# A change to a kernel

A Trainium2 kernel in raw Bass. Each change is traced through the code before it is run; then its result is given, and at the end why.

## The inputs

From the reference program:

~~~python
kernel_name = 'mk_prb_d4_jaxref_r8_578ae8'
~~~

The reference program's inputs, by name, type and shape:

~~~text
L0_attn_x: float32 [8, 512, 128]
L0_attn_Wq: float32 [128, 128]
L0_attn_bq: float32 [128]
L0_attn_Wk: float32 [128, 128]
L0_attn_bk: float32 [128]
L0_attn_Wv: float32 [128, 128]
L0_attn_bv: float32 [128]
L0_attn_temperature: float32 [16, 1, 1]
L0_ffn_w_gate: int32 [384, 128]
L0_ffn_w_up: int32 [384, 128]
L0_ffn_w_down: int32 [128, 384]
L1_attn_Wq: float32 [128, 128]
L1_attn_bq: float32 [128]
L1_attn_Wk: float32 [128, 128]
L1_attn_bk: float32 [128]
L1_attn_Wv: float32 [128, 128]
L1_attn_bv: float32 [128]
L1_attn_Wo: float32 [128, 128]
L1_attn_bo: float32 [128]
L1_ffn_r1_w: float32 [64, 134]
L1_ffn_r1_b: float32 [64]
L1_ffn_r2_w: float32 [32, 64]
L1_ffn_w_up: float32 [32, 512, 128]
L1_ffn_w_down: float32 [32, 128, 256]
L1_ffn_a_up: float32 [16, 256, 128]
L1_ffn_a_down: float32 [16, 128, 128]
L2_attn_Wq: float32 [128, 128]
L2_attn_Wk: float32 [128, 128]
L2_attn_Wv: float32 [128, 128]
L2_attn_Wm1: float32 [32, 128]
L2_attn_bm1: float32 [32]
L2_attn_Wm2: float32 [16, 32]
L2_attn_bm2: float32 [16]
L2_attn_Wproj: float32 [128, 128]
L2_attn_Wfc: float32 [512, 128]
L2_attn_Wcp: float32 [128, 512]
L2_ffn_w_g: float32 [8, 128]
L2_ffn_c_fc: float32 [8, 128, 512]
L2_ffn_c_proj: float32 [8, 512, 128]
L3_attn_Wq: float32 [128, 128]
L3_attn_Wk: float32 [128, 128]
L3_attn_Wv: float32 [128, 128]
L3_attn_Wb: float32 [128, 4]
L3_attn_conv_q_w: float32 [128, 4]
L3_attn_conv_k_w: float32 [128, 4]
L3_attn_conv_v_w: float32 [128, 4]
L3_attn_ms_w3: float32 [128, 3]
L3_attn_ms_w15: float32 [128, 15]
L3_attn_ms_w31: float32 [128, 31]
L3_attn_kernel_mix_w: float32 [96, 32]
L3_attn_channel_mixer_w: float32 [128, 128]
L3_attn_fusion_w1: float32 [140, 256]
L3_attn_fusion_b1: float32 [256]
L3_attn_fusion_w2: float32 [256, 12]
L3_attn_fusion_b2: float32 [12]
L3_attn_o_norm_w: float32 [32]
L3_attn_Wo: float32 [128, 128]
L3_ffn_v_first: float32 [4, 256, 128]
L3_ffn_capital_shares: float32 [3]
L3_ffn_ln1_w: float32 [128]
L3_ffn_ln1_b: float32 [128]
L3_ffn_ln2_w: float32 [128]
L3_ffn_ln2_b: float32 [128]
L3_ffn_Wr: float32 [128, 128]
L3_ffn_Wv: float32 [128, 128]
L3_ffn_Wo: float32 [128, 128]
L3_ffn_Ws: float32 [128, 128]
L3_ffn_K_rwkv: float32 [2, 128, 512]
L3_ffn_V_rwkv: float32 [2, 512, 128]
L3_ffn_conf_rwkv: float32 [2, 128]
L3_ffn_W1: float32 [128, 128]
L3_ffn_W2: float32 [128, 128]
L3_ffn_W3: float32 [128, 128]
L3_ffn_conf_trans: float32 [128]
L3_ffn_w_diff: float32 [128]
L3_ffn_W_aff: float32 [128, 3]
L3_ffn_W_bridge: float32 [128, 128]
~~~

## The kernel

This version passes the check below. Parts that the changes do not touch are left out, as marked.

~~~python
import itertools
from contextlib import ExitStack
import numpy as np
import concourse.bass as bass
from concourse import mybir
F32 = mybir.dt.float32
I32 = mybir.dt.int32
U32 = mybir.dt.uint32
BF16 = mybir.dt.bfloat16
F16 = mybir.dt.float16
ALU = mybir.AluOpType
ACT = mybir.ActivationFunctionType
AX = mybir.AxisListType
NB, T, C = 8, 512, 128
R = T // 128
# ... lines 16 to 18 left out
EPS = 1e-5
# ... lines 20 to 22 left out
    def sb(self, name, shape, dt=F32):
        return self.ctx.enter_context(self.nc.sbuf_tensor(name, shape, dt))
    def ps(self, name, shape, dt=F32):
        return self.ctx.enter_context(self.nc.psum_tensor(name, shape, dt))
    def sem(self, name):
        self.sems.append(self.nc.alloc_semaphore(name))
        return self.sems[-1]
# ... lines 30 to 38 left out
def layer_norm(nc, g, tag, src, dst, dst_T, scale=1.0, bias=None, by_row=False, ahead=None, again=False):
# ... lines 40 to 42 left out
        stats = g.stats
        var, std, rstd = (k.sb(f"ln{tag}_{n}", [128, NB * R // 2, 2]) for n in ("var", "std", "rstd"))
        ps = k.ps(f"ln{tag}_ps", [128, 3, T])
        var_ready, std_ready, rstd_ready, xn_ready, last_ready, turned, copied = (g.sem(f"ln{tag}_{n}") for n in (
            "var_ready", "std_ready", "rstd_ready", "xn_ready", "last_ready", "turned", "copied"))
        def normalise(eng, b, r):
            n, s = divmod(b * R + r, 2)
            return eng.tensor_scalar(dst[:, b, r], src[:, b, r], stats[:, n, s, 1:2], rstd[:, n, s:s + 1],
                                     ALU.subtract, ALU.mult)
# ... lines 52 to 54 left out
                def _(sp):
                    ahead(sp)
# ... lines 57 to 76 left out
            def _(pool):
                pool.wait_ge(rstd_ready, 1)
                for b in range(NB):
                    normalise(pool, b, R - 1).then_inc(last_ready, 1)
# ... lines 81 to 155 left out
def attention0(nc, g, w, zeros, empty, beside):
    ctx = ExitStack()
    with ctx:
# ... lines 159 to 188 left out
            var, std, rstd = (k1.sb(f"ln0_{n}", [128, NB * R // 2, 2]) for n in ("var", "std", "rstd"))
# ... lines 190 to 262 left out
                    def normalise(b, rows):
                        for r in range(rows):
                            n, s = divmod(b * R + r, 2)
                            m = v.tensor_scalar(g.XN[:, b, r], g.X[:, b, r], stats[:, n, s, 1:2], rstd[:, n, s:s + 1],
                                                ALU.subtract, ALU.mult)
                        m.then_inc(S["xn_ready"], 1)
# ... lines 269 to 324 left out
                    def taken(b):
                        a.wait_ge(S["turned"], b + 1)
                        a.activation(g.XT[:, b], ps_t[b % 2][:], ACT.Identity).then_inc(S["copied"], 1)
# ... lines 328 to 366 left out
        NE = 16
# ... lines 368 to 371 left out
        S = {n: g.sem(f"a0_{n}") for n in (
            "scores_ready", "max_ready", "exp_ready", "scale_ready", "used", "added",
            "k_made", "k_read", "v_made", "kv_ready", "q_made", "q_read", "parts_ready", "spilled")}
# ... lines 375 to 388 left out
        with nc.Block(no_gpsimd_drain=True) as block:
# ... lines 390 to 465 left out
            def _(a):
                def body(b, s, has_prev):
                    for u in range(NU):
# ... lines 469 to 476 left out
                        for x in range(2):
                            m = a.activation(E[:, u % NE, x], bank(b, u)[:, x], ACT.Exp,
                                             bias=nmax[:, rd % 2, r1, x, q:q + 1], accum_out=Z[:, rd % 2, r1, x, q:q + 1])
# ... lines 480 to 482 left out
            def _(pe):
# ... lines 484 to 496 left out
                def outputs(b, s, rd, part):
                    i, rr = divmod(rd, 2)
                    r1, half = divmod(part, 2)
# ... lines 500 to 569 left out
        S = {n: g.sem(f"f0_{n}") for n in ("weights", "gu", "sig", "h", "out", "added")}
        with nc.Block(no_gpsimd_drain=True) as block:
            @block.sync
            def _(sp):
                ahead(sp)
            @block.gpsimd
            def _(pool):
                for b in range(XSLOTS, NB):
                    pool.wait_ge(S["gu"], (b - XSLOTS + 1) * NH)
                    split_x(pool, g, b, rest[:])
# ... lines 580 to 656 left out
    S = {n: g.sem(f"a1p_{n}") for n in ("projected", "evicted", "v_done", "v_read", "mixed", "rotated", "rested", "cast")}
# ... lines 658 to 725 left out
def attention_rows1(nc, k, w, rows_q, rows_k, v_rows):
    KR = HD * TERMS
    A = {"bo": k.sb("a1_bo", [128, C]), "Wo": k.sb("a1_Wo", [128, 2, C]),
         "Qh": k.sb("a1_Qh", [128, 2, 8, T], BF16), "Kh": k.sb("a1_Kh", [128, 2, 8, T], BF16),
         "Vb": k.sb("a1_V", [128, 2, R, C]),
         "loaded": nc.alloc_semaphore("a1_loaded"), "ones": nc.alloc_semaphore("a1_ones"),
         "v_loaded": [nc.alloc_semaphore(f"a1_v_loaded{s}") for s in range(2)],
         "rows": [[nc.alloc_semaphore(f"a1_rows{s}{hf}") for hf in range(2)] for s in range(2)]}
# ... lines 734 to 760 left out
def attend1(nc, g, A, P, batches, move, ahead, Y, got, weight):
    SCALE = float(1.0 / np.sqrt(HD))
    KR = HD * TERMS
    max_rows, V1, nmax, maxT, max_rest, max_parts, OZ, rZ, rZw, S = (P[n] for n in (
        "max_rows", "V1", "nmax", "maxT", "max_rest", "max_parts", "OZ", "rZ", "rZw", "sems"))
# ... lines 766 to 771 left out
    with ctx:
        k = Core(nc, ctx)
        NE = 8
# ... lines 775 to 805 left out
        def unit(u):
            i, r2 = divmod(u, 8)
            r, q = divmod(r2, 2)
            return i, r, q
        with nc.Block(no_gpsimd_drain=True) as block:
# ... lines 811 to 909 left out
            def _(v):
# ... lines 911 to 919 left out
                def turned(m):
# ... lines 921 to 1009 left out
            def _(pe):
                pe.wait_ge(A["loaded"], 2 * 16)
# ... lines 1012 to 1034 left out
                NP, W = 2, 256
# ... lines 1036 to 1053 left out
                def project(b, rows, out):
                    if rows.start == 0:
                        pe.wait_ge(S["slot_read"], slot_of["spread", 2 * b + 2, 0] + 1)
# ... lines 1057 to 1061 left out
                def turn(m):
# ... lines 1063 to 1075 left out
                def spread(m):
# ... lines 1077 to 1112 left out
                if ends:
# ... lines 1114 to 1117 left out
                    project(NB - 1, slice(0, 4), slot_bank(n)[:, 0]).then_inc(S["slot_made"], 1)
def top_two(v, P, hits, tops, rev, eq, rest, q):
# ... lines 1120 to 1123 left out
    for n in range(2):
# ... lines 1125 to 1134 left out
        if n == 0:
            v.scalar_tensor_tensor(rest, hits[0], -1e30, P, ALU.mult, ALU.add)
# ... lines 1137 to 1156 left out
def turn_rows(nc, g, tag, src, dst, E, beside=None):
    ctx = ExitStack()
    with ctx:
        k = Core(nc, ctx)
        ps = [k.ps(f"{tag}_turned{i}", [E, T]) for i in range(3)]
        turned, read_a, read_v = (g.sem(f"{tag}_{n}") for n in ("turned", "read_a", "read_v"))
        def spread(b):
            return (dst[:, b].rearrange("e (p r) -> e p r", r=R), ps[b % 3][:].rearrange("e (r p) -> e p r", r=R))
        with nc.Block(no_gpsimd_drain=True) as block:
            @block.tensor
            def _(pe):
                for b in range(NB):
                    if b >= 3:
                        pe.wait_ge(read_v if b % 2 == 0 else read_a, (b - 3) // 2 + 1)
                    for r in range(R):
                        m = pe.transpose(ps[b % 3][:, r * 128:(r + 1) * 128], src[:, b, r], g.ident[:])
                    m.then_inc(turned, 1)
            @block.scalar
            def _(a):
                for b in range(0, NB, 2):
                    a.wait_ge(turned, b + 1)
                    out, in_ = spread(b)
                    a.copy(out, in_).then_inc(read_a, 1)
            @block.vector
            def _(v):
                for b in range(1, NB, 2):
                    v.wait_ge(turned, b + 1)
                    out, in_ = spread(b)
                    v.tensor_copy(out, in_).then_inc(read_v, 1)
            if beside:
                @block.gpsimd
                def _(pool):
                    beside(pool)
def route1(nc, g, w, tops, idx_put, idx_get, ahead, A, weights, weights_loaded, rows):
    NE, CAP = 32, int(1.25 * NTOK / 32)
    NS = NE * CAP
    HALF = CAP // 2
    ctx = ExitStack()
    with ctx:
        k = Core(nc, ctx)
        NT = NB * R
        P = k.sb("f1_P", [128, NT, NE])
        hits = [k.sb(f"f1_hit{n}", [128, NT, NE]) for n in range(2)]
        slot = k.sb("f1_slot", [128, 2, NT])
        rev = k.sb("f1_rev", [128, NE])
        q, q2 = k.sb("f1_q", [128, NT]), k.sb("f1_q2", [128, 2, NT])
        xn = g.XN[:].rearrange("p b r c -> p (b r) c")
        def bc(t, shape):
            return t.unsqueeze(2).broadcast_to(shape)
        c1 = ExitStack()
# ... lines 1207 to 1318 stand in the diff
            "product", "evict", "cast", "mix", "rotate", "remain", "add_v", "spill", "landed"))
        EARLY = 9
        c2 = ExitStack()
        with c2:
            k2 = Core(nc, c2)
            eq, rest = k2.sb("f1_eq", SH), k2.sb("f1_rest", SH)
            sum4, sum2 = k2.sb("f1_sum4", [128, NT, 4]), k2.sb("f1_sum2", [128, NT, 2])
            sub, ex = g.sem("f1_sub"), g.sem("f1_ex")
            with nc.Block(no_gpsimd_drain=True) as block:
                @block.vector
                def _(v):
                    v.tensor_reduce(q[:], P[:], AX.X, ALU.max)
                    v.drain()
                    v.tensor_tensor(P[:], P[:], bc(q[:], SH), ALU.subtract).then_inc(sub, 1)
                    v.wait_ge(ex, 1)
                    v.tensor_reduce(sum4[:], P[:].rearrange("p t (n l) -> p t l n", l=4), AX.X, ALU.add)
# ... lines 1335 to 1339 left out
                    v.reciprocal(tops[0][:], q[:])
# ... lines 1341 to 1343 left out
                    v.tensor_tensor(P[:], P[:], bc(tops[0][:], SH), ALU.mult)
                    v.drain()
                    top_two(v, P[:], [h[:] for h in hits], [t[:] for t in tops], rev[:], eq[:], rest[:], q[:])
                    v.tensor_tensor(eq[:], hits[0][:], hits[1][:], ALU.add)
                    v.drain()
                    v.tensor_tensor(P[:], P[:], eq[:], ALU.mult)
                    v.tensor_tensor(slot[:, 0], tops[0][:], tops[1][:], ALU.add)
                    v.drain()
                    v.reciprocal(q[:], slot[:, 0])
# ... lines 1353 to 1356 left out
                def _(a):
                    a.wait_ge(sub, 1)
                    a.activation(P[:], P[:], ACT.Exp).then_inc(ex, 1)
# ... lines 1360 to 1366 left out
                def _(pool):
                    pool.wait_ge(weights_loaded, 4 * 16)
                    mix(pool, 0, 0)
                    mix(pool, 0, 1)
                    rotate(pool, 0)
                @block.tensor
                def _(pe):
                    pe.wait_ge(weights_loaded, 4 * 16)
                    for n in range(EARLY):
                        product(pe, n)
                @block.sync
                def _(sp):
                    A["constants"](sp)
        c3 = ExitStack()
        with c3:
# ... lines 1382 to 1390 left out
            turn_rows(nc, g, "f1_score", P[:].rearrange("p (b r) e -> p b r e", r=R), ST, NE, second_mix)
# ... lines 1392 to 1398 left out
            sums = k3.sb("f1_sums", [128, NB, NE])
# ... lines 1400 to 1411 left out
            S = {n: g.sem(f"f1_{n}") for n in ("spread", "count_ready", "folded", "cand_ready", "cand_turned", "above_ready",
# ... lines 1413 to 1416 left out
            with nc.Block(no_gpsimd_drain=True) as block:
                @block.sync
                def _(sp):
                    for p in range(NQ):
                        sp.dma_start(SQ[32 * p:32 * p + 32], ST[:, 2 * p:2 * p + 2].rearrange("e b t -> e (b t)")
                                     ).then_inc(S["spread"], 16)
                    for t, n in ((fold, "fold"), (less, "L2_less"), (base, "L1_base_row")):
                        sp.dma_start(t[:], w[n]).then_inc(S["spread"], 16)
# ... lines 1425 to 1461 left out
                def _(v):
# ... lines 1463 to 1466 left out
                    v.wait_ge(S["spread"], 7 * 16)
# ... lines 1468 to 1492 left out
                    v.tensor_copy(sum_above[:], sums[:]).then_inc(S["above_ready"], 1)
# ... lines 1494 to 1500 left out
                    v.tensor_copy(sum_equal[:], sums[:]).then_inc(S["equal_ready"], 1)
# ... lines 1502 to 1526 left out
                def _(pe):
                    pe.wait_ge(S["spread"], 7 * 16)
# ... lines 1529 to 1569 left out
def expert_weights1(nc, g, k, w):
    E = {"up": k.sb("f1_up", [C, NL1, 4, 128]), "down": k.sb("f1_down", [128, NL1, 2, C]),
         "aup": k.sb("f1_aup", [C, NL1 // 2, 2, 128]), "adown": k.sb("f1_adown", [128, NL1 // 2, 1, C]),
         "up_loaded": [nc.alloc_semaphore(f"f1e_up_loaded{i}") for i in range(NL1)],
         "down_loaded": [nc.alloc_semaphore(f"f1e_down_loaded{i}") for i in range(NL1)],
         "adapter": [nc.alloc_semaphore(f"f1e_adapter{i}") for i in range(NL1 // 2)],
         "xe": k.sb("f1_xe", [NTOK // 64 * 5 // 4, NL1, 2, C]),
         "rows_loaded": [nc.alloc_semaphore(f"f1e_rows_loaded{i}") for i in range(NL1)]}
# ... lines 1578 to 1591 left out
        rows = g.slots1.rearrange("(e p two) c -> e p two c", p=NTOK // 64 * 5 // 4, two=2)
# ... lines 1593 to 1597 left out
def experts1(nc, g, E, ye, stored):
    NE, CAP = 32, int(1.25 * NTOK / 32)
# ... lines 1600 to 1602 left out
    with ctx:
# ... lines 1604 to 1609 left out
        ps_x = k.ps("f1_ps_x", [C, 2, 512])
# ... lines 1611 to 1613 left out
        S = {n: g.sem(f"f1e_{n}") for n in ("x_turned", "xT_ready", "gu_done", "sg_ready", "h_ready", "y_done", "y_ready")}
        with nc.Block(no_gpsimd_drain=True) as block:
# ... lines 1616 to 1628 left out
            def _(pe):
                def turn(e):
                    pe.wait_ge(rows_loaded[e % NL], (e // NL + 1) * 16)
                    if e >= 2:
                        pe.wait_ge(S["xT_ready"], e - 1)
                    for h in range(2):
                        m = pe.transpose(ps_x[:, e % 2, h * HALF:(h + 1) * HALF], xe[:, e % NL, h], g.ident[0:HALF, 0:HALF])
                    m.then_inc(S["x_turned"], 1)
# ... lines 1637 to 1669 left out
            def _(v):
                def turned(e):
                    v.wait_ge(S["x_turned"], e + 1)
                    v.tensor_copy(xT[:, e % 2], ps_x[:, e % 2, 0:CAP]).then_inc(S["xT_ready"], 1)
                def hidden(e):
# ... lines 1675 to 1683 left out
                    v.tensor_scalar(hd[:, s, 2], hd[:, s, 2], 0.05, None, ALU.mult).then_inc(S["h_ready"], 1)
# ... lines 1685 to 1708 left out
            def _(pool):
                out_rows = g.outs1.rearrange("(e p two) c -> e p two c", p=HALF, two=2)
                for e in range(NE):
                    pool.wait_ge(S["y_ready"], e + 1)
                    pool.dma_start(out_rows[e], ye[:, e % NL]).then_inc(stored[e % NL], 16)
def layer1(nc, g, w):
    ctx = ExitStack()
    with ctx:
# ... lines 1717 to 1731 left out
        P = attention_state1(nc, k)
# ... lines 1733 to 1778 left out
def route2(nc, g, w, tops, idx_put, mix, consts, loaded, scatter_first):
    NE, CAP = 8, int(1.25 * NTOK * 2 / 8)
    NT = NB * R
# ... lines 1782 to 1784 left out
    with ctx:
# ... lines 1786 to 1792 left out
        wg, rev, base, less = consts
# ... lines 1794 to 1799 left out
        ps_h = [k.ps(f"a2_ps_h{i}", [32, T]) for i in range(2)]
        ps_x = [k.ps(f"a2_ps_x{i}", [C, T]) for i in range(4)]
        ps_p = k.ps("f2_ps_p", [128, NB, R, KE])
        S = {n: g.sem(f"f2_{n}") for n in ("scores_done", "scores_read", "scores_turned", "logits_ready",
                                           "hits_ready", "counted", "put_ready", "gap_ready", "exp_ready", "nbm2_ready",
                                           "hid_done", "hid_ready", "made", "taken")}
        with nc.Block(no_gpsimd_drain=True) as block:
            @block.gpsimd
            def _(pool):
                pool.wait_ge(S["put_ready"], 1)
                scatter_first(pool)
            @block.tensor
            def _(pe):
# ... lines 1813 to 1837 left out
                def hidden(b):
                    if b >= 2:
                        pe.wait_ge(S["hid_ready"], b - 1)
                    pe.matmul(ps_h[b % 2][:], mix["Wm1"][:], g.XT[:, b], start=True, stop=True).then_inc(S["hid_done"], 1)
# ... lines 1842 to 1920 left out
            def _(a):
                def hidden(b):
                    a.wait_ge(S["hid_done"], b + 1)
                    a.activation(hid[:, b % 2], ps_h[b % 2][:], ACT.Relu, bias=mix["bm1"][:]).then_inc(S["hid_ready"], 1)
# ... lines 1925 to 1946 left out
def experts_and_scan2(nc, g, w, mix, yT, first, bufs, weights_at, put, ahead, stored):
    NE, CAP = 8, int(1.25 * NTOK * 2 / 8)
# ... lines 1949 to 1953 left out
    NT = len(ORDER)
# ... lines 1955 to 1960 left out
    with ctx:
# ... lines 1962 to 1971 left out
        ps_x, ps_y = k.ps("f2_ps_x", [128, T]), k.ps("f2_ps_y", [128, T])
        ps_h = k.ps("f2_ps_h", [128, NF, TS])
        S = {n: g.sem(f"f2m_{n}") for n in ("x_turned", "xT_ready", "h_done", "r_ready", "h_ready", "y_done", "y_ready",
                                            "gated", "k_spread", "v_spread", "expanded", "k_read", "kv_done", "scanned",
                                            "state_ready", "picked", "sum_read", "q_spread", "row_ready")}
        xl = [g.sem(f"f2m_x_loaded{i}") for i in range(2)]
        in_rows = g.slots2.rearrange("(n p two) c -> n p (two c)", p=128, two=2)
        with nc.Block(no_gpsimd_drain=True) as block:
# ... lines 1980 to 2013 left out
            def _(pe):
                def spread(ps, name, sel, i, turn):
# ... lines 2016 to 2044 left out
                def turn(t):
# ... lines 2046 to 2094 left out
                def copy(i):
                    if i < ALL:
                        a.wait_ge(S["k_spread"], i + 1)
                        if i >= 3:
                            a.wait_ge(S["kv_done"], i - 2)
                        a.copy(gk_e[:, i % 3], ps_k[:]).then_inc(S["k_read"], 1)
# ... lines 2101 to 2104 left out
                def hidden(t):
                    a.wait_ge(S["h_done"], t + 1)
                    if t >= 2:
                        a.wait_ge(S["y_done"], t - 1)
                    rows = hr[:, t % 2]
                    a.activation(rows, ps_h[:], ACT.Relu).then_inc(S["r_ready"], 1)
                    a.drain()
                    a.activation(rows, rows, ACT.Square).then_inc(S["h_ready"], 1)
# ... lines 2113 to 2176 left out
    NT = len(ORDER)
# ... lines 2178 to 2191 left out
        S = {n: g.sem(f"{tag}_{n}") for n in ("k_spread", "v_spread", "expanded", "k_read", "kv_done", "scanned", "state_ready", "picked",
                                           "y_read")}
        with nc.Block(no_gpsimd_drain=True) as block:
            @block.sync
            def _(sp):
                ahead(sp)
# ... lines 2198 to 2247 left out
                def copy(i):
                    a.wait_ge(S["k_spread"], i + 1)
                    if i >= 3:
                        a.wait_ge(S["kv_done"], i - 2)
                    a.copy(gk_e[:, i % 3], ps_k[:]).then_inc(S["k_read"], 1)
# ... lines 2253 to 2288 left out
            def _(pool):
                for i in range(ALL):
                    if i:
                        pool.wait_ge(S["scanned"], i)
                    beside(pool, i)
# ... lines 2294 to 2307 left out
        S = {n: g.sem(f"a2m_{n}") for n in ("y_done", "w_done", "w_ready", "sq_ready", "y_added", "f_done",
                                            "f_read", "h_ready", "m_steps", "m_done", "m_added")}
        with nc.Block(no_gpsimd_drain=True) as block:
            @block.sync
            def _(sp):
                for s in stored:
                    sp.wait_ge(s, 20 * 32)
                rows = g.outs2.rearrange("(n b p r) c -> n b p (r c)", n=2, b=NB, r=R)
                for b in range(NB):
                    for n in range(2):
                        sp.dma_start(Y[:, n, b * R:(b + 1) * R].rearrange("p r c -> p (r c)"), rows[n, b]
                                     ).then_inc(got[b], 16)
# ... lines 2320 to 2362 left out
                def taken(b):
                    a.wait_ge(S["y_done"], b + 1)
                    if b >= 2:
                        a.wait_ge(S["y_added"], b - 1)
                    a.activation(sq[:, b % 2].rearrange("p r c -> p (r c)"), ps_y[b % 2][:], ACT.Square
                                 ).then_inc(S["sq_ready"], 1)
# ... lines 2369 to 2517 left out
            var, std, rstd = (km.sb(f"ln3_{n}", [128, 2, NS, 2]) for n in ("var", "std", "rstd"))
# ... lines 2519 to 2526 left out
            def normalise(eng, which, dst, b, r):
                n, s = divmod(b * R + r, 2)
                return eng.tensor_scalar(dst[:, b, r], g.X[:, b, r], g.stats[:, n, s, 1:2], rstd[:, which, n, s:s + 1],
                                         ALU.subtract, ALU.mult)
            with nc.Block(no_gpsimd_drain=True) as block:
                @block.sync
                def _(sp):
                    load_weights(sp)
# ... lines 2535 to 2545 left out
                    def turn_x(b):
                        pe.wait_ge(S["xn_first"], b + 1)
                        pe.wait_ge(S["xn_rest"], b + 1)
                        if b:
                            pe.wait_ge(S["x_ready"], b)
                        for r in range(R):
                            m = pe.transpose(ps_x[:, r * 128:(r + 1) * 128], g.XN[:, b, r, :], g.ident[:])
                        m.then_inc(S["x_turned"], 1)
# ... lines 2554 to 2608 left out
                def _(pool):
                    pool.wait_ge(S["rstd_ready"], 1)
                    for b in range(NB):
                        normalise(pool, 1, rows, b, R - 1).then_inc(S["last_row"], 1)
                        for r in range(1, R):
                            m = normalise(pool, 0, g.XN, b, r)
                        m.then_inc(S["xn_rest"], 1)
                    pool.wait_ge(S["xn_rest"], NB)
                @block.vector
                def _(v):
                    def rows_out(b):
                        for r in range(R - 1):
                            m = normalise(v, 1, rows, b, r)
                        m.then_inc(S["rows_ready"], 1)
                        normalise(v, 0, g.XN, b, 0).then_inc(S["xn_first"], 1)
# ... lines 2624 to 2663 left out
    NT = NB * R
# ... lines 2665 to 2667 left out
        bidw, cap, rev, W, steps, part, less = weights
# ... lines 2669 to 2674 left out
        sums, posn = k.sb("f3_sums", [128, NB, 2]), k.sb("f3_posn", [128, NT, 2])
# ... lines 2676 to 2682 left out
        S = {n: g.sem(f"f3r_{n}") for n in ("bids_done", "conf_ready", "hits_ready", "counted", "put_ready", "g_done", "g_ready",
                                            "y_done", "y_added")}
        with nc.Block(no_gpsimd_drain=True) as block:
            @block.sync
            def _(sp):
                ahead(sp)
            @block.gpsimd
            def _(pool):
                pool.wait_ge(S["put_ready"], 1)
                for i in range(FIRST_SCATTERS3):
                    scatter(pool, i)
# ... lines 2694 to 2734 left out
            def _(a):
                a.wait_ge(S["bids_done"], NB)
                a.activation(conf[:], ps_b[:, :, 0:4], ACT.Sigmoid).then_inc(S["conf_ready"], 1)
# ... lines 2738 to 2805 left out
                v.tensor_copy(E3["rows"][:], second[:])
# ... lines 2807 to 2826 left out
        scale, bias = g.ln_cols[:, 2:3], g.ln_cols[:, 3:4]
# ... lines 2828 to 2830 left out
        ps_x = [k.ps(f"f3t_ps_x{i}", [C, TILE3]) for i in range(2)]
        ps_h = [k.ps(f"f3t_ps_h{i}", [128, TILE3]) for i in range(3)]
        ps_y = [k.ps(f"f3t_ps_y{i}", [128, R * C]) for i in range(2)]
        S = {n: g.sem(f"f3t_{n}") for n in ("x_turned", "xT_ready", "h_done", "relu_ready", "h_ready", "y_done", "y_ready")}
# ... lines 2835 to 2850 left out
            def _(pool):
                for t in range(3, TILES3):
                    pool.wait_ge(S["y_done"], t - 2)
                    E3["fetch"](pool, t)
            @block.tensor
            def _(pe):
                def turn(t):
                    pe.wait_ge(E3["xl"][t % 2], (t // 2 + 1) * 16)
                    if t >= 2:
                        pe.wait_ge(S["xT_ready"], t - 1)
                    for q in range(R):
                        m = pe.transpose(ps_x[t % 2][:, q * 128:(q + 1) * 128], xe[:, t % 2, q], g.ident[:])
                    m.then_inc(S["x_turned"], 1)
# ... lines 2864 to 2916 left out
            def _(v):
                for t in range(TILES3):
                    for f in range(NF):
                        v.wait_ge(S["relu_ready"], NF * t + f + 1)
                        v.tensor_tensor(hr[:, t % 2, f], hr[:, t % 2, f], hr[:, t % 2, f], ALU.mult).then_inc(S["h_ready"], 1)
# ... lines 2922 to 2926 left out
              "rows": k.sb("f3_weight_rows", [128, TILES3], U32), "weight": k.sb("f3_weight", [128, NB * R]),
# ... lines 2928 to 2996 left out
def chunk_inputs3(nc, g, consts, consts_loaded, VT, G, MK2, spill, mats, scatter):
# ... lines 2998 to 3000 left out
    with ctx:
# ... lines 3002 to 3016 left out
        ps_a, ps_l = k.ps("a3_ps_a", [128, T]), k.ps("a3_ps_l", [128, T])
        S = {n: g.sem(f"a3a_{n}") for n in (
            "mk_done", "mk_read", "we_ready", "proj_done", "beta_done", "beta_ready", "sig_ready", "y_ready", "sq_ready",
            "sums_done", "roots_ready", "rs_ready", "spread_done", "normed", "kb_ready", "hc_ready", "a_done", "l_done",
            "a_masked", "l_masked", "v_done", "v_taps", "v_summed", "v_sig", "v_gated", "vb_ready")}
# ... lines 3022 to 3025 left out
        with nc.Block(no_gpsimd_drain=True) as block:
# ... lines 3027 to 3052 left out
                def rows_out(n):
                    for t in itertools.islice(tiles, n):
                        scatter(pool, t)
# ... lines 3056 to 3195 left out
            def _(v):
# ... lines 3197 to 3217 left out
                def tap(n, s):
                    col = OFF[n] + SIZE[n] - 1 - s
# ... lines 3220 to 3266 left out
def recurrence3(nc, g, w, VT, G, taps, MS, MK2, OT, spill, mats, invs, first_rows, first_weights):
    NC3 = T // 32
    NHB = 2 * NB
    NG = NB * 4 * NC3 // 128
    CH = 32
    ctx = ExitStack()
    with ctx:
# ... lines 3274 to 3279 left out
        both = k.sb("a3_M_BT", [128, NG * CH * CH])
# ... lines 3281 to 3287 left out
        turned = k.sb("a3_turned", [128, NB, 32])
        OTn = OT[:].rearrange("p b (n c) -> p b n c", c=32)
        c1 = ExitStack()
        with c1:
            k1 = Core(nc, c1)
# ... lines 3293 to 3302 left out
            loaded = [g.sem(f"a3c_loaded{i}") for i in range(RING3)]
# ... lines 3304 to 3349 left out
                def _(pool):
                    for n in range(3):
                        pool.wait_ge(S["w_done"], 2 * n + 3)
                        first_weights(pool, n)
# ... lines 3354 to 3475 left out
        S = {n: g.sem(f"a3s_{n}") for n in ("out_read", "conv_done")}
# ... lines 3477 to 3523 left out
def fusion3(nc, g, w, VT, MS, OT, E3, out_rows):
    NH = 4 * R
    ctx = ExitStack()
    with ctx:
        k = Core(nc, ctx)
        W1x, W1f = k.sb("a3f_W1x", [C, 256]), k.sb("a3f_W1f", [64, 256])
        b1 = k.sb("a3f_b1", [128, 2])
# ... lines 3531 to 3546 left out
        ps_h = k.ps("a3f_ps_h", [128, 2, T])
        ps_l = k.ps("a3f_ps_l", [128, NH, 3])
        ps_o, ps_y = k.ps("a3f_ps_o", [C, T]), k.ps("a3f_ps_y", [128, T])
        S = {n: g.sem(f"a3d_{n}") for n in (
            "loaded", "wo_ready", "turned", "br_ready", "F_ready", "F_turned", "FT_ready", "h_done", "h_ready", "l_done",
            "l_read", "diff_ready", "exp_ready", "o_ready", "sq_ready", "ss_ready", "root_ready", "on_ready", "o_turned", "oT_ready",
            "y_done", "y_read", "x_done")}
# ... lines 3554 to 3556 left out
        def by_row(x):
# ... lines 3558 to 3562 left out
        with nc.Block(no_gpsimd_drain=True) as block:
# ... lines 3564 to 3574 left out
            def _(pool):
                for i, s in enumerate(E3["stored"]):
                    pool.wait_ge(s, (TILES3 + 1 - i) // 2 * 16)
                for t in range(NB * R):
                    pool.indirect_dma_start(
                        Y[:, t], None, g.outs1,
                        bass.IndirectOffsetOnAxis(ap=E3["get"][:, t:t + 1], axis=0)).then_inc(got[t // R], 16)
            @block.tensor
            def _(pe):
                def turn(b, n):
                    i = 3 * b + n
                    if i >= 2:
                        pe.wait_ge(S["br_ready"], i - 1)
                    x = (MS[:, b], OT[:, b], VT[:, b, PAD3:PAD3 + T])[n]
                    for r in range(R):
                        m = pe.transpose(ps_t[i % 2][:, r * 128:(r + 1) * 128], by_row(x)[:, r], g.ident[:])
                    m.then_inc(S["turned"], 1)
# ... lines 3592 to 3598 left out
                def hidden(b):
# ... lines 3600 to 3608 left out
                def logits(b):
# ... lines 3610 to 3631 left out
                for i in range(-2, NB + 2):
# ... lines 3633 to 3636 left out
                    if b_hid == 0:
                        pe.wait_ge(S["loaded"], NLD)
# ... lines 3639 to 3653 left out
            def _(a):
                def branch(b, n):
# ... lines 3656 to 3658 left out
                    a.wait_ge(S["turned"], i + 1)
                    a.copy(br[:, b % 3, n], ps_t[i % 2][:]).then_inc(S["br_ready"], 1)
                def features(b):
                    a.wait_ge(S["F_turned"], b + 1)
                    if b:
                        a.wait_ge(S["h_done"], b)
                    a.activation(FT[:].rearrange("f (p r) -> f p r", r=R), in_time(ps_f[:]), ACT.Copy, scale=1.0 / 32
                                 ).then_inc(S["FT_ready"], 1)
                def hidden(b):
                    a.wait_ge(S["h_done"], b + 1)
                    if b:
                        a.wait_ge(S["l_done"], b)
                    for c in range(2):
                        m = a.activation(hid[:, c].rearrange("f (r p) -> f r p", r=R), by_row(ps_h[:, c]), ACT.Gelu,
                                         bias=b1[:, c:c + 1])
                    m.then_inc(S["h_ready"], 1)
# ... lines 3675 to 3682 left out
                def roots(b):
# ... lines 3684 to 3686 left out
                    a.activation(root[:], ss[:], ACT.Sqrt, scale=1.0 / 32).then_inc(S["root_ready"], 1)
                def out_turned(b):
# ... lines 3689 to 3691 left out
                    a.copy(oT[:], ps_o[:]).then_inc(S["oT_ready"], 1)
                for i in range(-2, NB + 2):
# ... lines 3694 to 3707 left out
                    if b_hid == 0:
                        a.wait_ge(S["loaded"], NLD)
# ... lines 3710 to 3714 left out
            def _(v):
                def features(b, n):
# ... lines 3717 to 3734 left out
                def normalise(b):
                    v.wait_ge(S["root_ready"], b + 1)
                    v.reciprocal(root[:], root[:])
                    v.drain()
                    v.tensor_tensor(heads(o[:, b % 3]), heads(o[:, b % 3]), root[:].unsqueeze(2).broadcast_to([128, NH, 32]),
                                    ALU.mult).then_inc(S["on_ready"], 1)
                def sums(b):
# ... lines 3742 to 3773 left out
                for i in range(-2, NB + 3):
                    b_in, b_hid, b_sum, b_norm, b_out, b_add = turns(i)
                    if b_in is not None:
                        features(b_in, 0)
                        features(b_in, 1)
                    if b_sum == 0:
                        v.wait_ge(S["loaded"], NLD)
# ... lines 3781 to 3783 left out
                    if b_norm is not None:
                        normalise(b_norm)
                    if b_add is not None:
                        add_out(b_add)
                    if b_sum is not None:
                        sums(b_sum)
                    if b_in is not None:
                        features(b_in, 2)
                    if b_sum is not None:
                        square_sums(b_sum)
STAGES = ("ln0", "a0", "f0", "ln1", "L1", "ln2", "L2", "L3")
NO_TOKEN = 1.0e6
def build(nc, w, out):
    ctx = ExitStack()
    with ctx:
        g = Core(nc, ctx)
        g.X = g.sb("X", [128, NB, R, C])
        g.XW = g.sb("XW", [128, NB, R, C + 1])
        g.XN = g.XW[:, :, :, 0:C]
        g.XT = g.sb("XT", [C, NB, T])
        g.ident = g.sb("ident", [128, 128])
        g.stats = g.sb("stats", [128, NB * R // 2, 2, 3])
# ... lines 3806 to 3837 left out
                for i in range(2 * b - 4, 2 * b - 2):
                    sp.dma_start(flat[:, i * 10 * (C + 1):(i + 1) * 10 * (C + 1)], empty[:].rearrange("p n c -> p (n c)")
                                 ).then_inc(g.slots_zeroed, 16)
            if b == 6:
                zero_rows(sp, g.slots1, 1280)
        def beside_first_ffn(sp):
            zero_rows(sp, g.outs2, 1024)
            sp.wait_ge(g.slots_zeroed, 16 * 20)
        run = {
# ... lines 3847 to 3853 stand in the diff
            "L3": lambda: layer3(nc, g, w, out.rearrange("b (p r) c -> p b (r c)", r=R)),
        }
        for s in STAGES:
            if s == "ln1":
                until_l1.close()
            if s == "ln2":
                until_l2.close()
            g.recycle_sems()
            run[s]()
def layout(inputs):
# ... lines 3864 to 3884 left out
    turned = [(np.arange(C) - 32 * n) % C for n in range(4)]
    a["L2_W"] = np.stack([a["L2_attn_Wk"].T[:, turned[3]], a["L2_attn_Wv"].T[:, turned[1]], a["L2_attn_Wq"].T], axis=1)
    a["L2_Wm1"] = a["L2_attn_Wm1"].T
    a["L2_bm1"] = a["L2_attn_bm1"].reshape(32, 1)
    a["L2_Wm2"] = np.stack([a["L2_attn_Wm2"].T[:, turned[n] // HD] for n in (3, 3)], axis=1)
    a["L2_bm2"] = np.stack([a["L2_attn_bm2"][turned[n] // HD] for n in (3, 3)], axis=1)
    row = np.arange(128)
# ... lines 3892 to 3900 left out
    a["L1_r1a"] = a["L1_ffn_r1_w"].T[:C]
    a["L1_r1b"] = a["L1_ffn_r1_w"].T[C:]
    a["L1_b1"] = a["L1_ffn_r1_b"].reshape(64, 1)
    a["L1_r2"] = a["L1_ffn_r2_w"].T
    a["rev32"] = np.tile(np.arange(32, 0, -1, dtype=f), (128, 1))
    part = np.arange(128)
    same = part[:, None] % 32 == part[None, :] % 32
# ... lines 3908 to 3965 left out
~~~

## The check

Each version is built for the chip and then run in the instruction-level simulator with its race detector on. The run must end, and the outputs must be finite and agree with the reference within bounds. A version can fail by a data race, a semaphore race, a deadlock, NaN or inf, wrong values, a read of memory that it has not written, or a refusal by the build. The simulator fills memory that was never written with NaN and refuses most reads of bytes that still belong to an earlier tile. The race detector takes semaphore waits and drains, with what follows from them, as order. Queue order serves between TensorE's matmuls and transposes, except in the row-tile case below; on another engine it does not order a compute instruction's write after an earlier compute instruction's read, whatever the distance. It also counts as data races, when nothing orders them, two engines on one PSUM bank and 32-partition quadrant, reads included; two matmuls from different row tiles of one tiling mode into one bank and quadrant; and two Pool instructions in which different Q7 cores both read or both write the same 16 partitions, the cores being counted from each operand's start partition. A wait on an engine's compute instruction covers its earlier compute instructions. Most reads of SBUF or PSUM bytes last written under another tensor's name are refused, padding included.

## Change 1, to the kernel above

~~~diff
--- before.py
+++ after.py
@@ -1207,112 +1207,173 @@
         with c1:
             k1 = Core(nc, c1)
             r1a, r1b = k1.sb("f1_r1a", [C, 64]), k1.sb("f1_r1b", [6, 64])
-            b1, r2 = k1.sb("f1_b1", [64, 1]), k1.sb("f1_r2", [64, NE])
+            b1, r2 = k1.sb("f1_b1", [128, 1]), k1.sb("f1_r2", [128, NE])
+            var, std, rstd, energy = (k1.sb(f"ln1_{n}", [128, NT]) for n in ("var", "std", "rstd", "energy"))
             stats = k1.sb("f1_stats", [128, NT, 6])
-            bst = k1.sb("f1_bst", [128, NT // 2, 2, 3])
             tmp = k1.sb("f1_tmp", [128, NT, C])
             stT = k1.sb("f1_stT", [6, 2, T])
-            hT = k1.sb("f1_hT", [64, 2, T])
-            ps_h = [k1.ps(f"f1_ps_h{i}", [64, T]) for i in range(2)]
+            hT = k1.sb("f1_hT", [128, 2, T])
+            ps_x = [k1.ps(f"ln1_turn{i}", [128, T]) for i in range(2)]
+            ps_h = [k1.ps(f"f1_ps_h{i}", [128, T]) for i in range(2)]
             ps_t = [k1.ps(f"f1_ps_t{i}", [6, T]) for i in range(2)]
-            ps_l = [k1.ps(f"f1_ps_l{i}", [128, R, NE]) for i in range(2)]
-            S = {n: g.sem(f"f1_{n}") for n in ("loaded", "abs_ready", "sums", "roots", "stats_ready", "turned", "stT_ready",
-                                               "h_done", "h_ready", "logits", "logits_read")}
-            NG = 4
-            GT = NT // NG
+            ps_l = [k1.ps(f"f1_ps_l{i}", [128, NB // 2, R, NE]) for i in range(2)]
+            S = {n: g.sem(f"f1_{n}") for n in ("loaded", "var_ready", "std_ready", "rstd_ready", "energy_ready", "roots",
+                                               "xn_ready", "last_ready", "x_turned", "x_ready", "abs_ready", "stats_ready",
+                                               "turned", "stT_ready", "h_done", "h_ready", "logits")}
+            NP = NB // 2
+            GT = NT // NP
+            mean = g.stats[:, :, :, 1:2].rearrange("p n s o -> p (n s o)")
+            spread = g.stats[:, :, :, 2:3].rearrange("p n s o -> p (n s o)")
+            def normalise(eng, t):
+                return eng.tensor_scalar(xn[:, t], g.X[:, t // R, t % R], mean[:, t:t + 1], rstd[:, t:t + 1],
+                                         ALU.subtract, ALU.mult)
             with nc.Block(no_gpsimd_drain=True) as block:
                 @block.sync
                 def _(sp):
-                    for t, n in ((r1a, "L1_r1a"), (r1b, "L1_r1b"), (b1, "L1_b1"), (r2, "L1_r2"), (rev, "rev32")):
+                    for t, n in ((r1a, "L1_r1a"), (r1b, "L1_r1b"), (rev, "rev32")):
                         sp.dma_start(t[:], w[n]).then_inc(S["loaded"], 16)
+                    for half in range(2):
+                        rows = slice(64 * half, 64 * half + 64)
+                        sp.dma_start(b1[rows], w["L1_b1"]).then_inc(S["loaded"], 16)
+                        sp.dma_start(r2[rows], w["L1_r2"]).then_inc(S["loaded"], 16)
                     ahead(sp)
+                @block.gpsimd
+                def _(pool):
+                    pool.wait_ge(S["rstd_ready"], 1)
+                    for b in range(NB):
+                        normalise(pool, b * R + R - 1).then_inc(S["last_ready"], 1)
+                    pool.wait_ge(S["last_ready"], NB)
                 @block.vector
                 def _(v):
                     def col(n, ts=slice(0, NT)):
                         return stats[:, ts, n:n + 1].rearrange("p t o -> p (t o)")
-                    def moment(n):
-                        return bst[:, :, :, n:n + 1].rearrange("p n s o -> p (n s o)")
-                    for n in range(NT // 2):
-                        v.bn_stats(bst[:, n].rearrange("p s k -> p (s k)"), xn[:, 2 * n:2 * n + 2].rearrange("p s c -> p c s"))
-                    v.drain()
-                    v.tensor_copy(col(0), moment(1))
-                    v.tensor_tensor(q[:], moment(1), moment(1), ALU.mult)
-                    v.tensor_scalar(col(1), moment(2), 1.0 / (C - 1), None, ALU.mult)
-                    v.drain()
-                    v.scalar_tensor_tensor(col(4), q[:], float(C), moment(2), ALU.mult, ALU.add).then_inc(S["sums"], 1)
-                    for i in range(NG):
-                        ts = slice(i * GT, (i + 1) * GT)
+                    def rows_out(j):
+                        for b in (2 * j, 2 * j + 1):
+                            for r in range(R - 1):
+                                m = normalise(v, b * R + r)
+                            m.then_inc(S["xn_ready"], 1)
+                    def features(j):
+                        ts = slice(j * GT, (j + 1) * GT)
                         v.drain()
+                        v.wait_ge(S["last_ready"], 2 * j + 2)
                         v.tensor_reduce(col(2, ts), xn[:, ts], AX.X, ALU.min)
                         v.tensor_reduce(col(3, ts), xn[:, ts], AX.X, ALU.max)
-                        v.wait_ge(S["abs_ready"], i + 1)
+                        v.wait_ge(S["abs_ready"], j + 1)
                         v.tensor_scalar(tmp[:, ts], tmp[:, ts], 1e-6, None, ALU.is_lt)
                         v.drain()
                         v.tensor_reduce(q[:, ts], tmp[:, ts], AX.X, ALU.add)
                         v.drain()
                         v.tensor_scalar(col(5, ts), q[:, ts], 1.0 / C, None, ALU.mult).then_inc(S["stats_ready"], 1)
-                    for b in range(NB):
-                        v.wait_ge(S["logits"], b + 1)
-                        v.tensor_copy(P[:].rearrange("p (b r) e -> p b r e", r=R)[:, b], ps_l[b % 2][:]
-                                      ).then_inc(S["logits_read"], 1)
+                    v.tensor_scalar(var[:], spread, 1.0 / C, EPS, ALU.mult, ALU.add).then_inc(S["var_ready"], 1)
+                    v.memset(col(0), 0.0)
+                    v.wait_ge(S["std_ready"], 1)
+                    v.reciprocal(rstd[:], std[:]).then_inc(S["rstd_ready"], 1)
+                    v.drain()
+                    v.tensor_tensor(energy[:], spread, rstd[:], ALU.mult)
+                    v.drain()
+                    v.tensor_tensor(energy[:], energy[:], rstd[:], ALU.mult).then_inc(S["energy_ready"], 1)
+                    rows_out(0)
+                    rows_out(1)
+                    for j in range(NP):
+                        features(j)
+                        if j + 2 < NP:
+                            rows_out(j + 2)
+                    by_half = P[:].rearrange("p (j h r) e -> p j h r e", h=2, r=R)
+                    v.wait_ge(S["logits"], NP)
+                    for half in range(2):
+                        v.tensor_copy(by_half[:, :, half], ps_l[half][:])
                 @block.scalar
                 def _(a):
-                    def features(b):
+                    def taken(b):
+                        a.wait_ge(S["x_turned"], b + 1)
+                        a.copy(g.XT[:, b], ps_x[b % 2][:]).then_inc(S["x_ready"], 1)
+                    def absolutes(j):
+                        a.wait_ge(S["xn_ready"], 2 * j + 2)
+                        a.wait_ge(S["last_ready"], 2 * j + 2)
+                        a.activation(tmp[:, j * GT:(j + 1) * GT], xn[:, j * GT:(j + 1) * GT], ACT.Abs
+                                     ).then_inc(S["abs_ready"], 1)
+                    def stats_turned(b):
                         a.wait_ge(S["turned"], b + 1)
                         if b >= 2:
-                            a.wait_ge(S["h_done"], b - 1)
+                            a.wait_ge(S["h_done"], b // 2)
                         a.copy(stT[:, b % 2], ps_t[b % 2][:]).then_inc(S["stT_ready"], 1)
-                    def hidden(b):
-                        a.wait_ge(S["h_done"], b + 1)
-                        if b >= 2:
-                            a.wait_ge(S["logits"], b - 1)
-                        a.activation(hT[:, b % 2], ps_h[b % 2][:], ACT.Gelu, bias=b1[:]).then_inc(S["h_ready"], 1)
-                    for i in range(NG):
-                        if i == 2:
-                            a.wait_ge(S["sums"], 1)
-                            for n in (1, 4):
-                                c = stats[:, :, n:n + 1].rearrange("p t o -> p (t o)")
-                                a.activation(c, c, ACT.Sqrt).then_inc(S["roots"], 1)
-                        a.activation(tmp[:, i * GT:(i + 1) * GT], xn[:, i * GT:(i + 1) * GT], ACT.Abs
-                                     ).then_inc(S["abs_ready"], 1)
-                    features(0)
-                    for b in range(NB):
-                        if b + 1 < NB:
-                            features(b + 1)
-                        hidden(b)
+                    def hidden(j):
+                        a.wait_ge(S["h_done"], j + 1)
+                        if j >= 2:
+                            a.wait_ge(S["logits"], j - 1)
+                        a.activation(hT[:, j % 2], ps_h[j % 2][:], ACT.Gelu, bias=b1[:]).then_inc(S["h_ready"], 1)
+                    a.wait_ge(S["var_ready"], 1)
+                    a.activation(std[:], var[:], ACT.Sqrt).then_inc(S["std_ready"], 1)
+                    a.wait_ge(S["energy_ready"], 1)
+                    for n, scale in ((1, 1.0 / (C - 1)), (4, 1.0)):
+                        a.activation(stats[:, :, n:n + 1].rearrange("p t o -> p (t o)"), energy[:], ACT.Sqrt, scale=scale
+                                     ).then_inc(S["roots"], 1)
+                    a.wait_ge(S["loaded"], 7 * 16)
+                    for j in range(2):
+                        absolutes(j)
+                        taken(2 * j)
+                        taken(2 * j + 1)
+                    for j in range(NP):
+                        stats_turned(2 * j)
+                        stats_turned(2 * j + 1)
+                        if j + 2 < NP:
+                            absolutes(j + 2)
+                        hidden(j)
+                        if j + 2 < NP:
+                            taken(2 * j + 4)
+                            taken(2 * j + 5)
                 @block.tensor
                 def _(pe):
-                    def turn(b):
+                    def turn_x(b):
+                        pe.wait_ge(S["xn_ready"], b + 1)
+                        if b >= 2:
+                            pe.wait_ge(S["x_ready"], b - 1)
+                        for r in range(R):
+                            if r == R - 1:
+                                pe.wait_ge(S["last_ready"], b + 1)
+                            m = pe.transpose(ps_x[b % 2][:, r * 128:(r + 1) * 128], xn[:, b * R + r], g.ident[:])
+                        m.then_inc(S["x_turned"], 1)
+                    def turn_stats(b):
                         pe.wait_ge(S["stats_ready"], b // 2 + 1)
                         if b >= 2:
                             pe.wait_ge(S["stT_ready"], b - 1)
                         for r in range(R):
                             m = pe.transpose(ps_t[b % 2][:, r * 128:(r + 1) * 128], stats[:, b * R + r], g.ident[:])
                         m.then_inc(S["turned"], 1)
-                    def hidden(b):
-                        if b >= 2:
-                            pe.wait_ge(S["h_ready"], b - 1)
-                        pe.matmul(ps_h[b % 2][:], r1a[:], g.XT[:, b], start=True, stop=False)
-                        pe.wait_ge(S["stT_ready"], b + 1)
-                        pe.matmul(ps_h[b % 2][:], r1b[:], stT[:, b % 2], start=False, stop=True).then_inc(S["h_done"], 1)
-                    def logits(b):
-                        pe.wait_ge(S["h_ready"], b + 1)
-                        if b >= 2:
-                            pe.wait_ge(S["logits_read"], b - 1)
+                    def hidden(j):
+                        if j >= 2:
+                            pe.wait_ge(S["h_ready"], j - 1)
+                        pe.wait_ge(S["x_ready"], 2 * j + 2)
+                        for half in range(2):
+                            pe.matmul(ps_h[j % 2][64 * half:64 * half + 64, :], r1a[:], g.XT[:, 2 * j + half],
+                                      start=True, stop=False)
+                        pe.wait_ge(S["stT_ready"], 2 * j + 2)
+                        for half in range(2):
+                            m = pe.matmul(ps_h[j % 2][64 * half:64 * half + 64, :], r1b[:], stT[:, half],
+                                          start=False, stop=True)
+                        m.then_inc(S["h_done"], 1)
+                    def logits(j):
+                        pe.wait_ge(S["h_ready"], j + 1)
                         for r in range(R):
-                            m = pe.matmul(ps_l[b % 2][:, r], hT[:, b % 2, r * 128:(r + 1) * 128], r2[:],
-                                          start=True, stop=True)
+                            for half in range(2):
+                                rows = slice(64 * half, 64 * half + 64)
+                                m = pe.matmul(ps_l[half][:, j, r], hT[rows, j % 2, r * 128:(r + 1) * 128], r2[rows],
+                                              start=True, stop=True)
                         m.then_inc(S["logits"], 1)
-                    pe.wait_ge(S["loaded"], 5 * 16)
+                    for b in range(4):
+                        turn_x(b)
+                    pe.wait_ge(S["loaded"], 7 * 16)
                     pe.wait_ge(S["roots"], 2)
-                    turn(0)
-                    for b in range(NB):
-                        if b + 1 < NB:
-                            turn(b + 1)
-                        hidden(b)
-                        if b:
-                            logits(b - 1)
-                    logits(NB - 1)
+                    for j in range(NP):
+                        turn_stats(2 * j)
+                        turn_stats(2 * j + 1)
+                        hidden(j)
+                        if j + 2 < NP:
+                            turn_x(2 * j + 4)
+                            turn_x(2 * j + 5)
+                        if j:
+                            logits(j - 1)
+                    logits(NP - 1)
         SH = [128, NT, NE]
         J = projection1(nc, g, k, weights, weights_loaded, rows)
         product, evict, cast, mix, rotate, remain, add_v, spill, landed = (J[n] for n in (
@@ -3847,7 +3908,7 @@
             "ln0": lambda: None,
             "a0": lambda: attention0(nc, g, w, zeros, empty, beside_first_attention),
             "f0": lambda: ffn0(nc, g, w, beside_first_ffn),
-            "ln1": lambda: layer_norm(nc, g, "1", g.X, g.XN, g.XT, by_row=True),
+            "ln1": lambda: None,
             "L1": lambda: layer1(nc, g, w),
             "ln2": lambda: None,
             "L2": lambda: layer2(nc, g, w),
~~~

### Trace

1. The diff, hunk by hunk.
- Allocations: `b1`, `r2`, `hT` grow to 128 partitions; new `var, std, rstd, energy`; `bst` goes; new `ps_x` (2), `ps_h` becomes [128, T], `ps_l` becomes [128, 4, 4, 32]; new semaphores, `sums` and `logits_read` go.
- `mean`, `spread` view `g.stats`; `normalise` writes `xn` from `g.X`.
- Sync: seven loads on `loaded`. Pool: row 3 of each batch.
- Vector: rstd, energy, `rows_out`, `features`, two final PSUM copies.
- Scalar: `taken`, `absolutes`, paired `hidden`. Tensor: `turn_x`, paired `hidden`, row-tiled `logits`.
- `"ln1"` becomes a no-op.

2. Space. Are PSUM banks enough? `ps_x` 2, `ps_h` 2, `ps_t` 2, `ps_l` 4·4·32·4 = 2048 bytes each, 2: eight banks, the exact count. The printed allocations of `route1` outside `c1` are SBUF; other live PSUM tensors of `layer1` are left out. SBUF gains 4·128 bytes and loses `bst` (384 bytes per partition); small.

3. The removed stage. `layer_norm` read `g.stats` without computing them in the printed lines, so an earlier stage fills them; that writer is left out. What `by_row=True` did is left out too. The new `taken(b)` copies four transposes in r-major order: column r·128+p. `stT` is built in the same order, `logits` slices `r*128:(r+1)*128` and yields partition p, row r, the layout of `P`. The old `hidden` added `g.XT[:, b]` and `stT` into one PSUM tile, so the old XT had this order. `mean[:, t]` is index n·2+s = t, equal to `divmod(b*R+r, 2)`. The (n s o) merge has steps 6, 3: mergeable. The old call had scale 1.0 and no bias.

4. Values. Old `bst` moment 1 is the mean, moment 2 the centred sum of squares (it was divided by C−1). With `g.stats` in the same three-slot layout, `var = spread/C + EPS`. Centred squares of xn equal spread·rstd² = `energy`; col 1 = sqrt(energy/127), col 4 = sqrt(energy) as mean(xn) ≈ 0; col 0 = 0 replaces rounding noise. Features agree to rounding.

5. Loads. Three plus 2·2 DMAs = 7; PE and ACT wait `7 * 16`, the full count. `w["L1_b1"]` is [64,1], `w["L1_r2"]` [64,32]: each fits a 64-row half. `turn_x` before that wait reads only `xn` and `g.ident`. `rev` is read after the block.

6. Vector prologue. `memset(col(0))` is followed by `v.drain()` and covered by `stats_ready`. `rstd` is drained before `energy`; the two `energy` steps have a drain between them. `rows_out(0)` reads `rstd` after both drains. ACT writes cols 1, 4 after `energy_ready`, which covers the memset; PE waits `roots` ≥ 2. Pool waits `rstd_ready`; all its operands start at partition 0, so each core stays on its own partitions, and the rows written are disjoint.

7. `features(j)`. The opening drain covers vector's own `xn` rows: pairs 0, 1 before j=0, `rows_out(2)` before j=1, `rows_out(3)` before j=2. `last_ready` ≥ 2j+2 covers Pool: 2, 4, 6, 8 against 8 increments. `tmp[ts]` is written by ACT, waited by `abs_ready` ≥ j+1; slices are disjoint. `stats_ready` on the last instruction covers cols 2, 3. `turn_stats(b)` waits b//2+1, maximum 4.

8. `ps_x`. Does `turn_x(b)` overwrite a bank still being copied? b=2 waits `x_ready` ≥ 1, `taken(0)`, bank 0; b=4 waits 3, `taken(2)`; b=7 waits 6, `taken(5)`. `taken` runs in order 0…7 and waits `x_turned` ≥ b+1. `hidden(j)` waits `x_ready` ≥ 2j+2 before reading XT.

9. `ps_t`, `stT`. `turn_stats(2)` waits `stT_ready` ≥ 1; b=7 waits 6. `stats_turned(b)` overwrites `stT[:, b%2]`, last read by `hidden(b//2 − 1)`, which raises `h_done` to b//2: b=2, 3 wait 1, b=6, 7 wait 3. The slot is free each time.

10. `ps_h` accumulation. Two groups share a bank; does the second `start=True` clear the first group's bits? The Trainium skill, "PSUM — Partial Sum Buffer", says the cleared region is the bank on the written quadrants only, and groups in different quadrants are independent. Half 0 writes quadrants 0–1, half 1 quadrants 2–3. These are column tiles; both operands start at partition 0, the same row position, so no row-tile conflict within one tiling mode. The r1b matmul onto an r1a result is unchanged in kind and is ordered by TensorE's queue. Reuse: `hidden(2)` waits `h_ready` ≥ 1, ACT's read of bank 0; j=3 waits 2. ACT's `hidden(2)` rewrites `hT[:, 0]` after `logits` ≥ 1; j=3 after 2.

11. `logits`. Rows 0–63 go to `ps_l[0]`, rows 64–127 to `ps_l[1]`: different row tiles, different banks, so they keep to that same page's rule that different row tiles may not access one bank at the same time. `hT[rows]` and `r2[rows]` both start at 0 or both at 64. Each single matmul writes its own 32 columns (j, r); `start=True` clears bits, not data, and nothing accumulates. Vector reads the banks only after `logits` ≥ 4, the final count. `by_half[:, j, half]` is tile j·8+half·4+r = batch 2j+half: correct. The two copies carry no increment; `P` is next read in the following block, as the last old copy was, behind the block end on the same engine.

12. Deadlock, run by hand. Vector: var; ACT std; rstd, energy; ACT roots; `rows_out(0,1)` gives `xn_ready` 4. PE turns 0, 1; ACT `absolutes(0)`, `taken(0,1)`; PE turns 2, 3; ACT `absolutes(1)`, `taken(2,3)`. Vector `features(0)`, `rows_out(2)`, `features(1)`, `rows_out(3)`: `xn_ready` 8.
j=0: PE `turn_stats(0,1)`, ACT `stats_turned(0,1)`, PE `hidden(0)`; ACT `absolutes(2)` needs `xn_ready` 6, met; `hidden(0)`; PE `turn_x(4,5)`, ACT `taken(4,5)`.
j=1: `turn_stats(2,3)`, `stats_turned` need `h_done` 1; PE `hidden(1)`, `turn_x(6,7)` need `x_ready` 5, 6, then `logits(0)`; ACT `absolutes(3)`, `hidden(1)`, `taken(6,7)`.
j=2: `stats_ready` 3 follows `abs_ready` 3; ACT `hidden(2)` needs `logits` 1, issued earlier; PE `logits(1)`.
j=3: PE `hidden(3)` needs `h_ready` 2, `x_ready` 8; `logits(2)`; ACT `hidden(3)` needs `logits` 2, already reached; `logits(3)`. No cycle appears.

13. Semaphores. Each has one incrementing engine; `loaded` is waited only at its full value. `last_ready` is waited at 8 by Pool before leaving. `ahead(sp)` now runs beside the normalisation; its body is left out. Names `ln1_var`, `ln1_std`, `ln1_rstd` are free since `layer_norm` tag "1" no longer runs.

14. Weighing. No unordered access, unmet wait or index error shows in the printed lines. The riskiest new access is the row-tiled `logits` matmul, closed by `ps_l[half]` giving each row tile a bank; next the shared `ps_h` bank, closed by the slice `64 * half:64 * half + 64`. Residual risk lies in unseen code: PSUM at exactly eight banks, earlier readers of `g.XN`/`g.XT` in `layer1`, and routing sensitivity to rounding. The forecast is a pass.

Verdict before the run: it passes the check (chance of passing: 77 in 100).

### Result

The version passed the check. It also gave the right result on a Trainium2 chip.

## Why change 1 passed

A near version failed with a data race:

~~~text
PsumBankConflict: PSUM bank conflict (core 0): PE WRITE(f1_ps_l) and the earlier PE WRITE(f1_ps_l) both use PSUM bank 6, partitions 0-31, and nothing orders them: the earlier instruction is PE instruction #1943 and engine PE is only synchronized with PE instructions through #1930. PSUM collision: two Tensor Engine matmuls from different row tiles (stationary operands at SBUF partitions 0 and 64, tiling mode 64x128) write the same PSUM bank quadrant (partitions 0-127 and 0-127) without ordering. The PE array runs different row tiles of one tiling mode concurrently; on trn2 this is NRT error 1004 (PSUM_COLLISION) at 4 or more fp32 columns per matmul and silently wrong sums at 1-2 columns.
[cut]
~~~

From that version to this one:

~~~diff
--- before.py
+++ after.py
@@ -1217,5 +1217,5 @@
             ps_h = [k1.ps(f"f1_ps_h{i}", [128, T]) for i in range(2)]
             ps_t = [k1.ps(f"f1_ps_t{i}", [6, T]) for i in range(2)]
-            ps_l = k1.ps("f1_ps_l", [128, NT, NE])
+            ps_l = [k1.ps(f"f1_ps_l{i}", [128, NB // 2, R, NE]) for i in range(2)]
             S = {n: g.sem(f"f1_{n}") for n in ("loaded", "var_ready", "std_ready", "rstd_ready", "energy_ready", "roots",
                                                "xn_ready", "last_ready", "x_turned", "x_ready", "abs_ready", "stats_ready",
@@ -1279,8 +1279,8 @@
                         if j + 2 < NP:
                             rows_out(j + 2)
-                    for j in range(2):
-                        ts = slice(j * NT // 2, (j + 1) * NT // 2)
-                        v.wait_ge(S["logits"], NP // 2 * (j + 1))
-                        v.tensor_copy(P[:, ts], ps_l[:, ts])
+                    by_half = P[:].rearrange("p (j h r) e -> p j h r e", h=2, r=R)
+                    v.wait_ge(S["logits"], NP)
+                    for half in range(2):
+                        v.tensor_copy(by_half[:, :, half], ps_l[half][:])
                 @block.scalar
                 def _(a):
@@ -1358,5 +1358,5 @@
                             for half in range(2):
                                 rows = slice(64 * half, 64 * half + 64)
-                                m = pe.matmul(ps_l[:, (2 * j + half) * R + r], hT[rows, j % 2, r * 128:(r + 1) * 128], r2[rows],
+                                m = pe.matmul(ps_l[half][:, j, r], hT[rows, j % 2, r * 128:(r + 1) * 128], r2[rows],
                                               start=True, stop=True)
                         m.then_inc(S["logits"], 1)
~~~

The riskiest place was the paired `logits(j)`. It alternates `half` = 0, 1 with `rows = slice(64 * half, 64 * half + 64)`, so neighbouring matmuls take `hT[rows, ...]` from SBUF partitions 0 and 64: two row tiles, both writing output partitions 0-127. The deciding rule stands in the message and in the Trainium skill, "PSUM — Partial Sum Buffer": different row tiles may not write one bank and quadrant at once, and TensorE queue order does not separate them.

In the near version `ps_l` was one tensor `[128, NT, NE]`, 32·32·4 = 4096 bytes, two banks of 16 tiles. The index `(2 * j + half) * R + r` puts pair j on tiles 8j to 8j+7, so both halves share a bank: j = 0, 1 the first, j = 2, 3 the second. The message reports this: two writes of `f1_ps_l` to bank 6, stationary operands at partitions 0 and 64, likely two matmuls of `logits(0)`.

Here `ps_l[half][:, j, r]` gives each row tile its own tensor of 4·4·32·4 = 2048 bytes, one bank. Each bank now fills over all four pairs, so the copy waits `v.wait_ge(S["logits"], NP)`, the full count of 4, and `by_half` restores tile 8j + 4·half + r. The chip run gave the right result; no chip run of the near version is shown.

The trace in hindsight. Step 11 decided it, naming the separate banks of `ps_l[half]` for the two row tiles, the exact line whose absence the near version's message reports; step 14 ranked it first. Steps 2, 3, 4 and 13 rested on left-out lines: other live PSUM tensors, the writer and layout of `g.stats`, `by_row=True`, the body of `ahead`. The pass settles these for this run: eight banks fit, the statistics and the XT order match, nothing in `layer1` reads `g.XN` or `g.XT` too early, and the zeroed column 0 leaves the outputs within bounds.

To carry over. When a change packs two batches into partition halves so that matmuls take operands from partitions 0 and 64, compute the PSUM bank of each output from its byte offset and check that the two row tiles write different banks; disjoint columns of one bank are not enough.
